# Rescheduling the setup phase: second key half moved into the paired FFN blocks, new overlay for its value tiles, and x1 moves issued from the sync queue

A Trainium2 kernel in raw Bass, reviewed for correctness before it was run.

## The reference

~~~python
import numpy as np
import jax
import jax.numpy as jnp
def _softmax(x, axis=-1):
    return jax.nn.softmax(x, axis=axis)
def _gelu(x):
    return jax.nn.gelu(x, approximate=True)
def _silu(x):
    return jax.nn.silu(x)
def _sigmoid(x):
    return jax.nn.sigmoid(x)
def _layernorm(x, axis=-1, eps=1e-05):
    m = jnp.mean(x, axis=axis, keepdims=True)
    v = jnp.var(x, axis=axis, keepdims=True)
    return (x - m) / jnp.sqrt(v + eps)
def _scatter_add(tgt, idx, src, axis=0):
    return tgt.at[idx].add(src)
def _segment_sum(src, seg, n):
    return jax.ops.segment_sum(src, seg, n)
kernel_name = 'mk_flamingo_gated_d1_seqx_r2_96e7a1'
def setup_inputs(seed: int=0):
    np.random.seed(seed)
    _w = jnp.asarray
    def _rec_inputs():
        import jax
        import jax.numpy as jnp
        _rk = jax.random.key(seed)
        x = -7.109e-05 + 0.9999 * jax.random.normal(jax.random.fold_in(_rk, 1), (4, 1024, 2048), jnp.float32)
        _lenS = 1024 - jax.random.randint(jax.random.fold_in(_rk, 7), (4,), 0, max(1, 1024 // 4) + 1, jnp.int32)
        _lenS2 = 64 - jax.random.randint(jax.random.fold_in(_rk, 8), (4,), 0, max(1, 64 // 4) + 1, jnp.int32)
        _ctx_4096P = jax.random.normal(jax.random.fold_in(_rk, 11), (4, 16, 2048), jnp.float32)
        _ctx_4096c = jax.random.dirichlet(jax.random.fold_in(_rk, 511), 0.3 * jnp.ones((16,), jnp.float32), (4, 64))
        _ctx_4096t = jnp.einsum('bsk,bkd->bsd', _ctx_4096c, _ctx_4096P)
        _ctx_4096t = _ctx_4096t * jax.lax.rsqrt(jnp.mean(jnp.square(_ctx_4096t)) + 1e-12) * 0.953939
        ctx_4096 = -0.00010331 + 0.999899 * (_ctx_4096t + 0.3 * jax.random.normal(jax.random.fold_in(_rk, 611), (4, 64, 2048), jnp.float32))
        _g = jax.random.normal(jax.random.fold_in(_rk, 9001), (2, 1), jnp.float32)
        _g = jnp.sign(_g) * jnp.maximum(jnp.abs(_g), 1.0) + (_g == 0) * 1.0
        g_xattn = _g[0]
        g_ffn = _g[1]
        return (x, ctx_4096, g_xattn, g_ffn)
    x, ctx_4096, g_xattn, g_ffn = _rec_inputs()
    def _L0_xattn_setup():
        import jax, jax.numpy as jnp
        import numpy as np
        key = jax.random.key(seed)
        k1, k2 = jax.random.split(key)
        B, Lq, Lk, D = (16, 512, 1024, 2048)
        query = jax.random.normal(k1, (B, Lq, D), dtype=jnp.float32)
        key_t = jax.random.normal(k2, (B, Lk, D), dtype=jnp.float32)
        return {'query': query, 'key': key_t}
    _L0_xattn_all = _L0_xattn_setup()
    _L0_xattn_in = {k: v for k, v in _L0_xattn_all.items() if k in ()}
    del _L0_xattn_all
    def _L0_ffn_setup():
        import jax, jax.numpy as jnp
        import numpy as np
        def binarize_weight(W):
            alpha = jnp.mean(jnp.abs(W), axis=tuple(range(1, W.ndim)), keepdims=True)
            return alpha * jnp.sign(W)
        key = jax.random.key(seed)
        k1, k2, k3 = jax.random.split(key, 3)
        B, S, D_IN, D_OUT = (4, 1024, 2048, 2048)
        x = jax.random.normal(k1, (B, S, D_IN), dtype=jnp.float32)
        weight_real = jax.random.normal(k2, (D_OUT, D_IN), dtype=jnp.float32)
        bias = jax.random.normal(k3, (D_OUT,), dtype=jnp.float32)
        return {'x': x, 'weight_real': weight_real, 'bias': bias}
    _L0_ffn_all = _L0_ffn_setup()
    _L0_ffn_in = {k: v for k, v in _L0_ffn_all.items() if k in ('weight_real', 'bias')}
    del _L0_ffn_all
    return {'x': x, 'ctx_4096': ctx_4096, 'g_xattn': g_xattn, 'g_ffn': g_ffn, 'L0_ffn_weight_real': _L0_ffn_in['weight_real'], 'L0_ffn_bias': _L0_ffn_in['bias']}
def reference(x, ctx_4096, g_xattn, g_ffn, L0_ffn_weight_real, L0_ffn_bias):
    import jax
    import jax.numpy as jnp
    def _L0_xattn_ref(query, key):
        import jax, jax.numpy as jnp
        import numpy as np
        a = jnp.einsum('bqd,bkd->bqk', query, key)
        e = jax.nn.softmax(a, axis=-1)
        c = jnp.einsum('bqk,bkd->bqd', e, key)
        return c
    def _L0_ffn_ref(x, weight_real, bias):
        import jax, jax.numpy as jnp
        import numpy as np
        def binarize_weight(W):
            alpha = jnp.mean(jnp.abs(W), axis=tuple(range(1, W.ndim)), keepdims=True)
            return alpha * jnp.sign(W)
        W = binarize_weight(weight_real)
        return jnp.einsum('bsi,oi->bso', x, W) + bias
    x = x + jnp.tanh(g_xattn[0]) * _L0_xattn_ref(_layernorm(x, axis=-1), ctx_4096)
    x = x + jnp.tanh(g_ffn[0]) * _L0_ffn_ref(_layernorm(x, axis=-1), L0_ffn_weight_real, L0_ffn_bias)
    return x
_drawn_inputs = setup_inputs
def setup_inputs(seed=0):
    import zlib
    import numpy as np
    out = dict(_drawn_inputs(seed))
    spreads = {}
    factors = {}
    for name, (base, spread) in spreads.items():
        noise = np.random.default_rng([zlib.crc32(name.encode()), seed]).standard_normal(out[name].shape)
        drawn = base * np.exp(spread * noise) if base else spread * noise
        out[name] = jnp.asarray(drawn.astype(out[name].dtype))
    for name, factor in factors.items():
        out[name] = (out[name] * factor).astype(out[name].dtype)
    return out
~~~

## The kernel before

This version passed the check below.

Parts that the change does not touch are left out, as marked.

~~~python
import concourse.bass as bass
from concourse import mybir
from contextlib import ExitStack
P = 128
BANK = 512
GROUP = BANK // P
LN_SCALE = 2.0 ** 10
PROB_SCALE = 2.0 ** 14
KEY_TOP = 2.0 ** 14
EPS = 1e-5
def flamingo_gated_kernel(
    nc: bass.Bass,
    x: bass.AP,
    ctx_keys: bass.AP,
    g_xattn: bass.AP,
    g_ffn: bass.AP,
    weight: bass.AP,
    bias: bass.AP,
    out: bass.AP,
):
    F32, F16, I32 = mybir.dt.float32, mybir.dt.float16, mybir.dt.int32
    ALU = mybir.AluOpType
    ACT = mybir.ActivationFunctionType
    X = mybir.AxisListType.X
    NB, S, D = x.shape
    NKEY = ctx_keys.shape[1]
    DO = weight.shape[0]
    NT = NB * S // P
    ND = D // P
    NC = D // BANK
    NG = ND // GROUP
    Q = P // 4
    NW = DO // P
    TILES_PER_BATCH = S // P
    RX, RW, RB = 4, 4, 3
    STEPS = 4
    FIRST = 3
    LOOPS = (NT - 5 - FIRST) // STEPS
    BLOCKS = 16
    assert NKEY * 2 == P and D == DO and NC == 4 and NG == 4 and NB == 4
    assert TILES_PER_BATCH == 2 * STEPS and NT == FIRST + STEPS * LOOPS + 5
    x_t = x.rearrange("b (t p) d -> (b t) p d", p=P)
    x_q = x.rearrange("b (t i c) (a n) -> (b t) a i c n", c=4, i=Q, a=4)
    out_t = out.rearrange("b (t p) d -> (b t) p d", p=P)
    ctx_t = ctx_keys.rearrange("(i b) k (a h n) -> i h (b k) a n", b=2, a=4, h=2)
    w_t = weight.rearrange("(t p) (a h n) -> t h p a n", p=P, a=4, h=2)
    SCORES_AT, PT_AT, C_AT, SPREAD_AT = 2, 4, {6: 0, 7: 1, 8: 2, 9: 3}, 8
    LATE_SCORES_AT, LATE_PT_AT, LATE_C_AT, LATE_SPREAD_AT = 9, 11, {12: 0, 13: 1, 14: 2, 15: 3}, 14
    LATE_FIRST_SPREAD_AT = 4
    PAIR_BLOCKS = 32
    PAIR_SPREAD = {3: 2, 15: 3}
    PAIR_SCORES = {8: 2, 20: 3}
    PAIR_PT = {10: 2, 22: 3}
    PAIR_C = {11: (2, 0), 12: (2, 1), 13: (2, 2), 14: (2, 3), 23: (3, 0), 24: (3, 1), 25: (3, 2), 26: (3, 3)}
    PAIR_ALPHA = {1: 0, 9: 1, 17: 2, 25: 3}
    CHUNK_GROUPS = NG * GROUP
    setup_order = [("keys", n) for n in range(NG)] + [("w", m) for m in range(12)]
    setup_order += [("keys", n) for n in range(NG, 2 * NG)] + [("w", m) for m in range(12, CHUNK_GROUPS)]
    for k in range(PAIR_BLOCKS):
        if k < 24:
            setup_order += [("w", CHUNK_GROUPS + 2 * k), ("w", CHUNK_GROUPS + 2 * k + 1)]
        if k in PAIR_ALPHA:
            setup_order += [("alpha", PAIR_ALPHA[k])]
    def seq_y(t, n):
        return 2 * n + t if isinstance(t, int) and t < 2 else t * 4 + n
    with ExitStack() as ctx:
        def sb(name, shape, dt=F32):
            return ctx.enter_context(nc.sbuf_tensor(name, shape, dt))
        def psum(name, shape):
            return ctx.enter_context(nc.psum_tensor(name, shape, F32))
        def sem(name):
            return ctx.enter_context(nc.semaphore(name))
        kt_dram = nc.dram_tensor("kt_dram", [NB - 1, P, ND * P], F16, kind="Internal").ap()
        kd_dram = nc.dram_tensor("kd_dram", [NB - 1, NKEY, 2 * D], F16, kind="Internal").ap()
# ... lines 75 to 84 left out
        xn2 = sb("xn2", [P, D])
        xs2 = sb("xs2", [P, D])
        factors = sb("factors", [P, 2, 4])
        spread = sb("spread", [P, 2, 4])
        same_i = sb("same_i", [P, P])
        own_c = sb("own_c", [P, 4])
        ytmp = sb("ytmp", [P, 2, BANK])
        wstage = sb("wstage", [P, RW, D // 2])
        kts = [b.bitcast(F16).rearrange("p (b a k) -> p b a k", b=2, a=ND) for b in (xn2[:, :], xr[:, 2, :])]
        khl = x1t
        ident = sb("ident", [P, P])
        ident16 = sb("ident16", [P, P], F16)
        ones = sb("ones", [P, P])
        alpha_in = sb("alpha_in", [P, GROUP, P])
        abs_sum = sb("abs_sum", [P, 2 * NW])
        logits = sb("logits", [P, NKEY])
        ex = sb("ex", [P, NKEY])
        prob = sb("prob", [P, 2, NKEY], F16)
        pt = sb("pt", [P, P], F16)
# ... lines 104 to 216 left out
        def chunk(n):
            return slice(n * BANK, (n + 1) * BANK)
        def columns(row, h):
            return row.rearrange("p (a h n) -> p h a n", a=4, h=2)[:, h]
        def laid_out(slot, h):
            return xr[:, slot, D // 2 * h:D // 2 * (h + 1)].rearrange("p (a n) -> p a n", a=4)
        def move_to_quadrants(queue, dst, src, moved):
            for a in range(4):
                queue.dma_start(dst[Q * a:Q * (a + 1), :], src[:, chunk(a)]).then_inc(moved, 16)
        def move_x1(queue, u):
            queue.wait_ge(xn2_set, u + 1)
            move_to_quadrants(queue, xs2, xn2, moved2)
        block = ctx.enter_context(nc.Block())
        @block.sync
        def _(sp):
            def load_quadrants(u):
                if not (isinstance(u, int) and u == 0):
                    sp.wait_ge(turned1, u)
# ... lines 235 to 245 left out
            def load_w(h):
# ... lines 247 to 253 left out
                sp.dma_start(wstage[:, h % RW, :].rearrange("p (a n) -> p a n", a=4),
                             w_t[h // 2, h % 2]).then_inc(w_in[h % RW], 16)
            def load_kt(batch):
                sp.dma_start(kt_cur[:, :, :].rearrange("p a b -> p (a b)"), kt_dram[batch - 1]).then_inc(kt_in, 16)
            def load_kd(batch):
                for c in range(2):
                    sp.dma_start(kd_cur[NKEY * c:NKEY * (c + 1), :, :].rearrange("p a b -> p (a b)"),
                                 kd_dram[batch - 1]).then_inc(kd_in, 16)
            for h in range(RW):
                load_w(h)
                if h == 1:
                    sp.dma_start(xr[:, 1, :], x_t[1]).then_inc(x_in[1], 16)
            sp.wait_ge(k_low, NG)
            sp.dma_start(kt_cur[:, :, :], kts[0][:, 0]).then_inc(kt_in, 16)
            sp.wait_ge(khl_low, 1)
            for c in range(2):
                sp.dma_start(kd_cur[NKEY * c:NKEY * (c + 1), :, :], khl[0:NKEY, 0, :, :]).then_inc(kd_in, 16)
            load_quadrants(1)
            for h in range(RW, 2 * NW):
                load_w(h)
                if h == RW + 1:
                    sp.dma_start(bias_b[:, :], bias.partition_broadcast(P)).then_inc(bias_in, 16)
                if h == RW + 5:
                    sp.wait_ge(kts_stored[1], 32)
                    sp.dma_start(xr[:, 2, :], x_t[2]).then_inc(x_in[2], 16)
                if h == RW + 6:
                    sp.wait_ge(k_tr, 2 * NG)
                    sp.wait_ge(khl_low, 2)
                    sp.dma_start(xr[:, 3, :], x_t[3]).then_inc(x_in[3], 16)
                if h in (RW + 5, RW + 15):
                    load_quadrants(2 if h == RW + 5 else 3)
            load_quadrants(4)
            def store(u, r):
                sp.wait_ge(y_added, 7 if isinstance(u, int) and u == 0 else u * NC + NC)
                sp.dma_start(out_t[u], xr[:, r, :]).then_inc(out_done[r], 16)
            def reload(u, r, times):
                sp.wait_ge(out_done[r], times * 16)
                sp.dma_start(xr[:, r, :], x_t[u + RX]).then_inc(x_in[r], 16)
            store(0, 0)
            reload(0, 0, 1)
            move_x1(sp, 3)
            store(1, 1)
# ... lines 296 to 299 left out
            sp.wait_ge(kts_stored[1], 32)
            sp.wait_ge(khl_stored[0], 16)
            sp.wait_ge(khl_stored[1], 16 * 2)
            with sp.Fori(0, LOOPS) as i:
                for j in range(STEPS):
# ... lines 305 to 308 left out
                    if j == 2:
                        batch = (i + 2) // 2
                        sp.wait_ge(scores_ready, i * STEPS + 2 * STEPS)
                        load_kt(batch)
                        sp.wait_ge(c_ready, i * STEPS * NC + 2 * STEPS * NC)
                        load_kd(batch)
                    move_x1(sp, t + 2)
# ... lines 316 to 326 left out
        def _(pool):
# ... lines 328 to 335 left out
            def rstd(u, mv, ve, r, mr, nm, mv_set, ve_set, r_set, mr_set, nm_set):
# ... lines 337 to 340 left out
                pool.wait_ge(r_set, u + 1)
                nc.gpsimd.tensor_tensor(mr[:, :], mv[:, 0:1], r[:, :], ALU.mult).then_inc(mr_set, 1)
                pool.wait_ge(mr_set, u + 1)
                nc.gpsimd.tensor_tensor(nm[:, :], zero[:, :], mr[:, :], ALU.subtract).then_inc(nm_set, 1)
            def rstd1(u):
                rstd(u, mv1, ve1, r1, mr1, nm1, mv1_set, ve1_set, r1_set, mr1_set, nm1_set)
            def rstd2(u):
                rstd(u, mv2, ve2, r2, mr2, nm2, mv2_set, ve2_set, r2_set, mr2_set, nm2_set)
            def add_bias(u, r):
                pool.wait_ge(xn2_set, u + 1)
                nc.gpsimd.tensor_tensor(xr[:, r, :], xr[:, r, :], bias_b[:, :], ALU.add).then_inc(x1b_set, 1)
            pool.wait_ge(kmax_set, 1)
            nc.gpsimd.partition_all_reduce(kmax_all[:, :], kmax[:, :], P, bass.bass_isa.ReduceOp.max).then_inc(kmax_all_set, 1)
            rstd1(0)
            def store_kt(i):
                pool.wait_ge(k_low, NG * (i + 1))
                for b in range(2):
                    if 2 * i + b > 0:
                        pool.dma_start(kt_dram[2 * i + b - 1].rearrange("p (a k) -> p a k", a=ND),
                                       kts[i][:, b]).then_inc(kts_stored[i], 16)
            def store_kd(i):
                pool.wait_ge(khl_low, i + 1)
                for b in range(2):
                    if 2 * i + b > 0:
                        pool.dma_start(kd_dram[2 * i + b - 1],
                                       khl[NKEY * b:NKEY * (b + 1), i, :, :].rearrange("p a b -> p (a b)")).then_inc(khl_stored[i], 16)
            store_kt(0)
            store_kd(0)
            rstd1(1)
            rstd2(0)
            store_kt(1)
            pool.wait_ge(gchain, 3)
            add_bias(0, 0)
            rstd2(1)
            store_kd(1)
            add_bias(1, 1)
            rstd1(2)
            rstd1(3)
            rstd2(2)
            add_bias(2, 2)
            rstd2(3)
            add_bias(3, 3)
            rstd1(4)
            rstd1(5)
            rstd2(4)
# ... lines 386 to 398 left out
        def _(act):
            def normalise1(u):
                act.wait_ge(spread_full, u + 1)
                nc.scalar.copy(spread[:, :, :].rearrange("p a b -> p (a b)"), s_ps[:, 0:8]).then_inc(spread_set, 1)
                act.wait_ge(spread_set, u + 1)
                act.wait_ge(xs1_in, u * 64 + 64)
                for c in range(4):
                    last = nc.scalar.activation(xs1[:, chunk(c)], xs1[:, chunk(c)], ACT.Identity,
                                                bias=spread[:, 1, c:c + 1], scale=spread[:, 0, c:c + 1])
                last.then_inc(xs1_set, 1)
            def normalise2(u, r):
                act.wait_ge(nm2_set, u + 1)
                if not (isinstance(u, int) and u == 0):
                    act.wait_ge(x1t_set, u)
                nc.scalar.activation(xn2[:, :], xr[:, r, :], ACT.Identity, bias=nm2[:, :],
                                     scale=r2[:, :]).then_inc(xn2_set, 1)
            def high_q(u):
                act.wait_ge(turned1, u + 1)
                if not (isinstance(u, int) and u == 0):
                    act.wait_ge(scores_ready, u)
                nc.scalar.activation(qt[:, 0, :], xn1[:, :], ACT.Copy, scale=LN_SCALE).then_inc(q_high, 1)
            def high_x1(u, slot):
                act.wait_ge(turned2, u + 1)
                if not isinstance(u, int) or u >= 3:
                    act.wait_ge(y_ready, u * NC - NC)
                elif u == 2:
                    act.wait_ge(y_ready, 7)
                nc.scalar.activation(x1t[:, slot, 0, :], xn2[:, :], ACT.Copy, scale=LN_SCALE).then_inc(x1_high, 1)
            def exp(u):
                act.wait_ge(neg_max_set, u + 1)
                nc.scalar.activation(ex[:, :], logits[:, :], ACT.Exp, bias=neg_max[:, :], scale=lscale[:, :],
                                     accum_out=sum_ex[:, :]).then_inc(ex_set, 1)
            def copy_pt(u):
                if not (isinstance(u, int) and u == 0):
                    act.wait_ge(c_ready, u * NC)
                act.wait_ge(pt_full, u + 1)
                nc.scalar.copy(pt[:, :], pt_ps).then_inc(pt_set, 1)
            def sign_group(m):
                w, g = m // NG, m % NG
                act.wait_ge(w_tr, m + 1)
                nc.scalar.activation(wsign[:, GROUP * g:GROUP * (g + 1), P * w:P * (w + 1)],
                                     setup_ps[:, setup_order.index(("w", m)) % RB, :].rearrange("p (a b) -> p a b", a=GROUP),
                                     ACT.Sign).then_inc(w_signed, 1)
            def abs_half(h):
                act.wait_ge(w_in[h % RW], 16 * (h // RW + 1))
                act.wait_ge(w_tr, 2 * h + 2)
                nc.scalar.activation(wstage[:, h % RW, :], wstage[:, h % RW, :], ACT.Abs,
                                     accum_out=abs_sum[:, h:h + 1]).then_inc(abs_act, 1)
            def sign_tile(w):
                for m in range(NG * w, NG * (w + 1)):
                    sign_group(m)
                abs_half(2 * w + 1)
            def key_high(i, g):
                act.wait_ge(k_tr, NG * i + g + 1)
                src = setup_ps[:, setup_order.index(("keys", NG * i + g)) % RB, :].rearrange(
                    "p (a b k) -> p b a k", a=GROUP, b=2)
                for b in range(2):
                    last = nc.scalar.activation(kts[i][:, b, GROUP * g:GROUP * (g + 1), 0:NKEY], src[:, b], ACT.Copy,
                                                scale=kscale[:, :])
                last.then_inc(k_high, 1)
            def khl_high_part(i):
                act.wait_ge(ctx_in[i], 32)
                for h in range(2):
                    last = nc.scalar.activation(columns(khl[:, i, 0, :], h), laid_out(2 + i, h), ACT.Copy,
                                                scale=kscale[:, :])
                last.then_inc(khl_high, 1)
            act.wait_ge(consts_in, 32)
            nc.scalar.activation(tanh_g[:, :], gates[:, :], ACT.Tanh).then_inc(tanh_set, 1)
            act.wait_ge(kchain, 4)
            for g in range(NG):
                key_high(0, g)
            normalise1(0)
            khl_high_part(0)
            high_q(0)
            sign_tile(0)
            sign_tile(1)
            exp(0)
            copy_pt(0)
            normalise1(1)
            for m in range(8, 12):
                sign_group(m)
            abs_half(5)
            act.wait_ge(kts_stored[0], 16)
            act.wait_ge(kt_in, 16)
            normalise2(0, 0)
            move_x1(act, 0)
            high_q(1)
            for g in range(NG):
                key_high(1, g)
            for m in range(12, 14):
                sign_group(m)
            exp(1)
            copy_pt(1)
            for m in range(14, 16):
                sign_group(m)
            act.wait_ge(khl_stored[0], 16)
            act.wait_ge(kd_in, 32)
            high_x1(0, 0)
            khl_high_part(1)
            abs_half(7)
            normalise2(1, 1)
            move_x1(act, 1)
            act.wait_ge(khl_stored[1], 16 * 2)
            high_x1(1, 1)
            for k in range(PAIR_BLOCKS):
                if k < 24:
                    sign_group(CHUNK_GROUPS + 2 * k)
                    sign_group(CHUNK_GROUPS + 1 + 2 * k)
                    if k % 2 == 1:
                        abs_half(2 * (GROUP + k // 2) + 1)
                if k in PAIR_SPREAD:
                    normalise1(PAIR_SPREAD[k])
                if k in (6, 18):
                    high_q(2 if k == 6 else 3)
                if k in PAIR_SCORES:
                    exp(PAIR_SCORES[k])
                if k in PAIR_PT:
                    copy_pt(PAIR_PT[k])
                if k == 16:
                    normalise2(2, 2)
                    move_x1(act, 2)
                if k == 28:
                    high_x1(2, 0)
            normalise2(3, 3)
            normalise1(4)
            high_x1(3, 1)
            high_q(4)
            exp(4)
            copy_pt(4)
            normalise1(5)
# ... lines 529 to 548 left out
        def _(dve):
# ... lines 550 to 553 left out
            def stats1_done(u):
                dve.wait_ge(stats1, u * NC + NC)
            def norm_mean1(u):
                nc.vector.bn_aggr(mv1[:, :], st1[:, :, :].rearrange("p a b -> p (a b)")).then_inc(mv1_set, 1)
            def stats2_done(u):
                dve.wait_ge(stats2, u * NC + NC)
            def norm_mean2(u):
                nc.vector.bn_aggr(mv2[:, :], st2[:, :, :].rearrange("p a b -> p (a b)")).then_inc(mv2_set, 1)
            def ln1_mean(u, r):
                for n in range(NC):
                    norm_stats1(u, r, n)
                stats1_done(u)
                norm_mean1(u)
            def turn(dst, src):
# ... lines 568 to 571 left out
                return last
            def place_factors(u):
                dve.wait_ge(nm1_set, u + 1)
                nc.vector.tensor_scalar(factors[:, 0, :], own_c[:, :], r1[:, 0:1], None, ALU.mult)
                nc.vector.tensor_scalar(factors[:, 1, :], own_c[:, :], nm1[:, 0:1], None, ALU.mult).then_inc(factors_set, 1)
            def turn_q(u):
                dve.wait_ge(xs1_set, u + 1)
                turn(xn1, xs1).then_inc(turned1, 1)
            def turn_x1(u):
                dve.wait_ge(moved2, u * 64 + 64)
                turn(xn2, xs2).then_inc(turned2, 1)
            def low_q(u):
                dve.wait_ge(q_high, u + 1)
                nc.vector.scalar_tensor_tensor(out=qt[:, 1, :], in0=xn1[:, :], scalar=LN_SCALE, in1=qt[:, 0, :],
# ... lines 586 to 599 left out
            def split_probs(u):
                dve.wait_ge(ex_set, u + 1)
                nc.vector.tensor_scalar(prob[:, 0, :], ex[:, :], PROB_SCALE, None, ALU.mult).then_inc(prob_high, 1)
                nc.vector.reciprocal(rec_ex[:, :], sum_ex[:, :]).then_inc(rec_set, 1)
                dve.wait_ge(prob_high, u + 1)
                nc.vector.scalar_tensor_tensor(out=prob[:, 1, :], in0=ex[:, :], scalar=PROB_SCALE, in1=prob[:, 0, :],
                                               op0=ALU.mult, op1=ALU.subtract).then_inc(prob_set, 1)
                dve.wait_ge(rec_set, u + 1)
                nc.vector.tensor_scalar(coef[:, :], rec_ex[:, :], gx[:, 0:1], None, ALU.mult).then_inc(coef_set, 1)
            def add_attention(u, r, n):
                dve.wait_ge(c_ready, u * NC + (n + 1))
                if n == 0:
                    dve.wait_ge(coef_set, u + 1)
                nc.vector.scalar_tensor_tensor(out=xr[:, r, chunk(n)], in0=c_ps[:, n % 2, :], scalar=coef[:, 0:1],
                                               in1=xr[:, r, chunk(n)], op0=ALU.mult, op1=ALU.add).then_inc(x1_set, 1)
            def norm_stats2(u, r, n):
                dve.wait_ge(x1_set, u * NC + (n + 1))
                nc.vector.bn_stats(st2[:, n, :], xr[:, r, chunk(n)]).then_inc(stats2, 1)
            def scale_y(t, n, r):
# ... lines 619 to 621 left out
                nc.vector.tensor_tensor(ytmp[:, bank, :], y_ps[:, bank, :], alpha_b[:, chunk(n)],
                                        ALU.mult).then_inc(y_scaled, 1)
            def add_y(t, n, r):
                k = seq_y(t, n)
# ... lines 626 to 630 left out
            def finish_y(t, n, r):
                scale_y(t, n, r)
                add_y(t, n, r)
            def sum_abs(w):
                h = 2 * w
                dve.wait_ge(w_in[h % RW], 16 * (h // RW + 1))
                nc.vector.tensor_reduce(abs_sum[:, h:h + 1], wstage[:, h % RW, :], X, ALU.add,
                                        apply_absolute_value=True).then_inc(abs_dve, 1)
            def spread_alpha(w):
                dve.wait_ge(abs_dve, w + 1)
                dve.wait_ge(abs_act, w + 1)
                if w >= GROUP:
                    dve.wait_ge(alpha_tr, w // GROUP)
                nc.vector.tensor_scalar(alpha_in[:, w % GROUP, :], ones[:, :], abs_sum[:, 2 * w:2 * w + 1],
                                        abs_sum[:, 2 * w + 1:2 * w + 2], ALU.mult, ALU.add).then_inc(alpha_in_set, 1)
            def take_alpha(n):
                dve.wait_ge(alpha_tr, n + 1)
                nc.vector.tensor_scalar(alpha_b[:, chunk(n)], setup_ps[:, setup_order.index(("alpha", n)) % RB, :],
                                        gy[:, 0:1], None, ALU.mult).then_inc(alpha_set, 1)
            def key_low(i, g):
                dve.wait_ge(k_high, NG * i + g + 1)
                src = setup_ps[:, setup_order.index(("keys", NG * i + g)) % RB, :].rearrange(
                    "p (a b k) -> p b a k", a=GROUP, b=2)
                for b in range(2):
                    dst = kts[i][:, b, GROUP * g:GROUP * (g + 1), :]
                    last = nc.vector.scalar_tensor_tensor(out=dst[:, :, NKEY:], in0=src[:, b], scalar=kscale[:, 0:1],
                                                          in1=dst[:, :, 0:NKEY], op0=ALU.mult, op1=ALU.subtract)
                last.then_inc(k_low, 1)
            def khl_low_part(i):
                dve.wait_ge(khl_high, i + 1)
                for h in range(2):
                    last = nc.vector.scalar_tensor_tensor(
                        out=columns(khl[:, i, 1, :], h), in0=laid_out(2 + i, h), scalar=kscale[:, 0:1],
                        in1=columns(khl[:, i, 0, :], h), op0=ALU.mult, op1=ALU.subtract)
                last.then_inc(khl_low, 1)
            nc.vector.memset(ones[:, :], 1.0).then_inc(ones_set, 1)
            dve.wait_ge(ident_set, 1)
            nc.vector.tensor_reduce(own_c[:, :], ident[:, :].rearrange("p (i c) -> p c i", c=4), X,
                                    ALU.add).then_inc(spreader_set, 1)
            for a in range(4):
                nc.vector.tensor_reduce(same_i[:, Q * a:Q * (a + 1)], ident[:, :].rearrange("p (i c) -> p i c", c=4), X,
                                        ALU.add).then_inc(spreader_set, 1)
            nc.vector.tensor_copy(ident16[:, :], ident[:, :]).then_inc(ident16_set, 1)
# ... lines 674 to 683 left out
            dve.wait_ge(kchain, 1)
            nc.vector.tensor_scalar(kinv[:, :], kpow[:, :], 2.0 ** -90, 1.0 / KEY_TOP, ALU.max, ALU.mult).then_inc(kchain, 1)
            dve.wait_ge(kchain, 2)
            nc.vector.reciprocal(kscale[:, :], kinv[:, :]).then_inc(kchain, 1)
            dve.wait_ge(kchain, 3)
            nc.vector.tensor_scalar(lscale[:, :], kinv[:, :], 1.0 / LN_SCALE, None, ALU.mult).then_inc(kchain, 1)
            nc.vector.tensor_scalar(neg_lscale[:, :], kinv[:, :], -1.0 / LN_SCALE, None, ALU.mult).then_inc(kchain, 1)
            dve.wait_ge(tanh_set, 1)
            nc.vector.tensor_scalar(gx[:, :], tanh_g[:, 0:1], kinv[:, 0:1], 1.0 / PROB_SCALE, ALU.mult,
                                    ALU.mult).then_inc(gchain, 1)
            nc.vector.tensor_scalar(gy[:, :], tanh_g[:, 1:2], 1.0 / (D * LN_SCALE), None, ALU.mult).then_inc(gchain, 1)
            dve.wait_ge(kchain, 5)
            dve.wait_ge(gchain, 2)
            ln1_mean(0, 0)
            key_low(0, 0)
# ... lines 699 to 705 left out
            sum_abs(0)
            place_factors(1)
            sum_abs(1)
            max_logits(0)
            split_probs(0)
            for n in range(NC):
                add_attention(0, 0, n)
                norm_stats2(0, 0, n)
            stats2_done(0)
            turn_q(1)
            norm_mean2(0)
            sum_abs(2)
            low_q(1)
            for g in range(NG):
                key_low(1, g)
            sum_abs(3)
            max_logits(1)
            split_probs(1)
            turn_x1(0)
            add_attention(1, 1, 0)
            norm_stats2(1, 1, 0)
            add_attention(1, 1, 1)
            norm_stats2(1, 1, 1)
            low_x1(0, 0)
            for n in range(2, NC):
                add_attention(1, 1, n)
                norm_stats2(1, 1, n)
            stats2_done(1)
            dve.wait_ge(bias_in, 16)
            nc.vector.tensor_scalar(bias_b[:, :], bias_b[:, :], tanh_g[:, 1:2], None, ALU.mult).then_inc(gchain, 1)
            norm_mean2(1)
            khl_low_part(1)
            dve.wait_ge(ones_set, 1)
            for w in range(GROUP):
                spread_alpha(w)
            turn_x1(1)
            low_x1(1, 1)
            for k in range(PAIR_BLOCKS):
                if k - 1 in PAIR_ALPHA:
                    take_alpha(PAIR_ALPHA[k - 1])
                if k < 24 and k % 2 == 0:
                    sum_abs(GROUP + k // 2)
                if k < 24 and k % 2 == 1:
                    spread_alpha(GROUP + k // 2)
                if k in (1, 13):
                    u = 2 if k == 1 else 3
                    ln1_mean(u, u)
                if k in (2, 14):
                    place_factors(2 if k == 2 else 3)
                if k in (5, 17):
                    turn_q(2 if k == 5 else 3)
                if k in (6, 18):
                    low_q(2 if k == 6 else 3)
                if k in PAIR_SCORES:
                    max_logits(PAIR_SCORES[k])
                    split_probs(PAIR_SCORES[k])
                if k in PAIR_C:
                    u, n = PAIR_C[k]
                    add_attention(u, u, n)
                    norm_stats2(u, u, n)
                    if n == NC - 1:
                        stats2_done(u)
                        norm_mean2(u)
                if k % 4 == 3 and k < 31:
                    if k % 8 == 3:
                        dve.wait_ge(alpha_set, k // 8 + 1)
                    finish_y(k // 4 % 2, k // 8, k // 4 % 2)
                if k == 26:
                    turn_x1(2)
                if k == 28:
                    low_x1(2, 0)
            finish_y(1, 3, 1)
            ln1_mean(4, 0)
            finish_y(2, 0, 2)
            place_factors(4)
            turn_x1(3)
            turn_q(4)
# ... lines 783 to 840 left out
        def _(pe):
# ... lines 842 to 854 left out
            def transpose_w(m):
                h = m // 2
                if m % 2 == 0:
                    pe.wait_ge(w_in[h % RW], 16 * (h // RW + 1))
                rows = wstage[:, h % RW, :].rearrange("p (m k) -> p k m", k=8)
                through_bank(("w", m), lambda b: rows[:, GROUP * (m % 2) + b], w_tr)
            def transpose_alpha(n):
                pe.wait_ge(alpha_in_set, GROUP * (n + 1))
                through_bank(("alpha", n), lambda b: alpha_in[:, b, :], alpha_tr)
            def spread_factors(u):
# ... lines 865 to 869 left out
            def scores(u):
                pe.wait_ge(q_set, u + 1)
                for k in range(ND):
                    for part in range(2):
                        last = nc.tensor.matmul(s_ps[:, 0:P], qt[:, part, P * k:P * (k + 1)], kt_cur[:, k, :],
                                                start=(k == 0 and part == 0), stop=(k == ND - 1 and part == 1))
                last.then_inc(scores_ready, 1)
            def transpose_probs(u):
                pe.wait_ge(prob_set, u + 1)
                nc.tensor.transpose(pt_ps, prob[:, :, :].rearrange("p a b -> p (a b)"), ident16[:, :]).then_inc(pt_full, 1)
            def attend(u, n):
                if n == 0:
                    pe.wait_ge(pt_set, u + 1)
                if not (isinstance(u, int) and u == 0 and n < 2):
                    pe.wait_ge(x1_set, u * NC + (n - 1))
                for part in range(2):
                    last = nc.tensor.matmul(c_ps[:, n % 2, :], pt[:, :], kd_cur[:, part, chunk(n)],
                                            start=(part == 0), stop=(part == 1))
                last.then_inc(c_ready, 1)
            def ffn_block(bank, slot, n, q):
                for k in range(4 * q, 4 * q + 4):
# ... lines 891 to 894 left out
                if q == 3:
                    last.then_inc(y_ready, 1)
            pe.wait_ge(ident_set, 1)
            for g in range(NG):
# ... lines 899 to 904 left out
            scores(0)
            pe.wait_ge(ident16_set, 1)
            transpose_probs(0)
            pe.wait_ge(pt_set, 1)
            spread_factors(1)
            pe.wait_ge(kd_in, 32)
            for n in range(NC):
                attend(0, n)
                transpose_w(8 + n)
            for g in range(NG):
                transpose_keys(1, g)
            pe.wait_ge(spread_set, 2)
            scores(1)
            transpose_w(12)
            transpose_w(13)
            transpose_probs(1)
            transpose_w(14)
            transpose_w(15)
            for n in range(NC):
                attend(1, n)
            for k in range(PAIR_BLOCKS):
                n, tile, q = k // 8, k // 4 % 2, k % 4
                if q == 0:
                    if tile == 0:
                        pe.wait_ge(w_signed, CHUNK_GROUPS * (n + 1))
                    if n == 0:
                        pe.wait_ge(x1t_set, tile + 1)
                    if n > 0:
                        pe.wait_ge(y_scaled, 2 * n + tile - 1)
                ffn_block(tile, tile, n, q)
                if k < 24:
                    transpose_w(CHUNK_GROUPS + 2 * k)
                    transpose_w(CHUNK_GROUPS + 1 + 2 * k)
                if k in PAIR_ALPHA:
                    transpose_alpha(PAIR_ALPHA[k])
                if k in PAIR_SPREAD:
                    spread_factors(PAIR_SPREAD[k])
                if k in PAIR_SCORES:
                    scores(PAIR_SCORES[k])
                if k in PAIR_PT:
                    transpose_probs(PAIR_PT[k])
                if k in PAIR_C:
                    attend(*PAIR_C[k])
            def step(t, r, attention=True, ln1=True, keys=None, late=False):
                scores_at, pt_at, c_at, spread_at = (
                    (LATE_SCORES_AT, LATE_PT_AT, LATE_C_AT, LATE_SPREAD_AT) if late else (SCORES_AT, PT_AT, C_AT, SPREAD_AT))
                pe.wait_ge(x1t_set, t + 1)
                for k in range(BLOCKS):
                    n, q = k // 4, k % 4
                    if q == 0:
                        pe.wait_ge(y_scaled, t * NC + (n - 1))
                    ffn_block(n % 2, r % 2, n, q)
                    if late and k == LATE_FIRST_SPREAD_AT:
# ... lines 958 to 960 left out
                    if attention:
                        if k == scores_at:
                            if keys is not None:
                                pe.wait_ge(kt_in, keys)
                            scores(t + 2)
                        if k == pt_at:
                            transpose_probs(t + 2)
                        if k in c_at:
                            if c_at[k] == 0 and keys is not None:
                                pe.wait_ge(kd_in, 2 * keys)
                            attend(t + 2, c_at[k])
            step(2, 2, late=True)
# ... lines 973 to 977 left out
_INS = ['x', 'ctx_4096', 'g_xattn', 'g_ffn', 'L0_ffn_weight_real', 'L0_ffn_bias']
_OUTS = [((4, 1024, 2048), 'float32')]
def kernel(**inputs):
# ... lines 981 to 986 left out
    for name in _INS:
        a = _np.ascontiguousarray(inputs[name])
        arrays[f"in_{name}_dram"] = a
        args.append(nc.dram_tensor(f"in_{name}_dram", a.shape, _mybir.dt.from_np(a.dtype), kind="ExternalInput").ap())
    for i, (shape, dtype) in enumerate(_OUTS):
        dt = _mybir.dt.from_np(_np.dtype(dtype))
        args.append(nc.dram_tensor(f"out_{i}_dram", shape, dt, kind="ExternalOutput").ap())
# ... lines 994 to 998 left out
~~~

## The change

The change shortens the path to the first FFN block by taking the second half of the context keys out of the prologue and doing it inside the 32 paired blocks, driven by tables such as `PAIR_W_COUNT` and `PAIR_KEYS`. The second value tile `khl[1]` now lies over `xn1`, so `x1t` slot 1 is free sooner, and tiles 2 and 3 of attention move to later blocks. The quadrant moves of x1 go to the sync queue, interleaved with the weight loads. The scalar engine handles weight sign groups through one helper, `sign_groups`, which also issues the absolute-sum half after each fourth group.

~~~diff
--- before.py
+++ after.py
@@ -47,19 +47,24 @@
     SCORES_AT, PT_AT, C_AT, SPREAD_AT = 2, 4, {6: 0, 7: 1, 8: 2, 9: 3}, 8
     LATE_SCORES_AT, LATE_PT_AT, LATE_C_AT, LATE_SPREAD_AT = 9, 11, {12: 0, 13: 1, 14: 2, 15: 3}, 14
     LATE_FIRST_SPREAD_AT = 4
     PAIR_BLOCKS = 32
-    PAIR_SPREAD = {3: 2, 15: 3}
-    PAIR_SCORES = {8: 2, 20: 3}
-    PAIR_PT = {10: 2, 22: 3}
-    PAIR_C = {11: (2, 0), 12: (2, 1), 13: (2, 2), 14: (2, 3), 23: (3, 0), 24: (3, 1), 25: (3, 2), 26: (3, 3)}
+    PAIR_STATS = {9: 2, 15: 3}
+    PAIR_PLACE = {10: 2, 16: 3}
+    PAIR_SPREAD = {11: 2, 20: 3}
+    PAIR_TURN = {13: 2, 22: 3}
+    PAIR_SPLIT = {14: 2, 23: 3}
+    PAIR_SCORES = {16: 2, 25: 3}
+    PAIR_PT = {18: 2, 27: 3}
+    PAIR_C = {19: (2, 0), 20: (2, 1), 21: (2, 2), 22: (2, 3), 28: (3, 0), 29: (3, 1), 30: (3, 2), 31: (3, 3)}
     PAIR_ALPHA = {1: 0, 9: 1, 17: 2, 25: 3}
+    PAIR_W_COUNT = [2, 2, 2, 6, 1, 1, 1, 1] + [2] * 16 + [0] * 8
+    PAIR_KEYS = {2: (0, 1), 3: (2, 3)}
     CHUNK_GROUPS = NG * GROUP
-    setup_order = [("keys", n) for n in range(NG)] + [("w", m) for m in range(12)]
-    setup_order += [("keys", n) for n in range(NG, 2 * NG)] + [("w", m) for m in range(12, CHUNK_GROUPS)]
+    setup_order = [("keys", n) for n in range(NG)] + [("w", m) for m in range(CHUNK_GROUPS)]
+    pair_w = [range(CHUNK_GROUPS + sum(PAIR_W_COUNT[:k]), CHUNK_GROUPS + sum(PAIR_W_COUNT[:k + 1])) for k in range(PAIR_BLOCKS)]
     for k in range(PAIR_BLOCKS):
-        if k < 24:
-            setup_order += [("w", CHUNK_GROUPS + 2 * k), ("w", CHUNK_GROUPS + 2 * k + 1)]
+        setup_order += [("w", m) for m in pair_w[k]] + [("keys", NG + g) for g in PAIR_KEYS.get(k, ())]
         if k in PAIR_ALPHA:
             setup_order += [("alpha", PAIR_ALPHA[k])]
     def seq_y(t, n):
         return 2 * n + t if isinstance(t, int) and t < 2 else t * 4 + n
@@ -90,9 +95,9 @@
         own_c = sb("own_c", [P, 4])
         ytmp = sb("ytmp", [P, 2, BANK])
         wstage = sb("wstage", [P, RW, D // 2])
         kts = [b.bitcast(F16).rearrange("p (b a k) -> p b a k", b=2, a=ND) for b in (xn2[:, :], xr[:, 2, :])]
-        khl = x1t
+        khl = [x1t[:, 0], xn1[:, :].bitcast(F16).rearrange("p (a n) -> p a n", a=2)]
         ident = sb("ident", [P, P])
         ident16 = sb("ident16", [P, P], F16)
         ones = sb("ones", [P, P])
         alpha_in = sb("alpha_in", [P, GROUP, P])
@@ -266,24 +271,31 @@
             sp.wait_ge(k_low, NG)
             sp.dma_start(kt_cur[:, :, :], kts[0][:, 0]).then_inc(kt_in, 16)
             sp.wait_ge(khl_low, 1)
             for c in range(2):
-                sp.dma_start(kd_cur[NKEY * c:NKEY * (c + 1), :, :], khl[0:NKEY, 0, :, :]).then_inc(kd_in, 16)
+                sp.dma_start(kd_cur[NKEY * c:NKEY * (c + 1), :, :], khl[0][0:NKEY]).then_inc(kd_in, 16)
             load_quadrants(1)
             for h in range(RW, 2 * NW):
                 load_w(h)
                 if h == RW + 1:
                     sp.dma_start(bias_b[:, :], bias.partition_broadcast(P)).then_inc(bias_in, 16)
-                if h == RW + 5:
+                if h == 7:
+                    move_x1(sp, 0)
+                if h == 10:
+                    load_quadrants(2)
+                if h == 13:
+                    move_x1(sp, 1)
+                if h == 15:
                     sp.wait_ge(kts_stored[1], 32)
                     sp.dma_start(xr[:, 2, :], x_t[2]).then_inc(x_in[2], 16)
-                if h == RW + 6:
+                if h == 17:
                     sp.wait_ge(k_tr, 2 * NG)
                     sp.wait_ge(khl_low, 2)
                     sp.dma_start(xr[:, 3, :], x_t[3]).then_inc(x_in[3], 16)
-                if h in (RW + 5, RW + 15):
-                    load_quadrants(2 if h == RW + 5 else 3)
+                if h == 25:
+                    load_quadrants(3)
             load_quadrants(4)
+            move_x1(sp, 2)
             def store(u, r):
                 sp.wait_ge(y_added, 7 if isinstance(u, int) and u == 0 else u * NC + NC)
                 sp.dma_start(out_t[u], xr[:, r, :]).then_inc(out_done[r], 16)
             def reload(u, r, times):
@@ -362,19 +374,19 @@
                 pool.wait_ge(khl_low, i + 1)
                 for b in range(2):
                     if 2 * i + b > 0:
                         pool.dma_start(kd_dram[2 * i + b - 1],
-                                       khl[NKEY * b:NKEY * (b + 1), i, :, :].rearrange("p a b -> p (a b)")).then_inc(khl_stored[i], 16)
+                                       khl[i][NKEY * b:NKEY * (b + 1)].rearrange("p a b -> p (a b)")).then_inc(khl_stored[i], 16)
             store_kt(0)
             store_kd(0)
             rstd1(1)
             rstd2(0)
-            store_kt(1)
             pool.wait_ge(gchain, 3)
             add_bias(0, 0)
             rstd2(1)
+            add_bias(1, 1)
+            store_kt(1)
             store_kd(1)
-            add_bias(1, 1)
             rstd1(2)
             rstd1(3)
             rstd2(2)
             add_bias(2, 2)
@@ -443,12 +455,13 @@
                 act.wait_ge(w_in[h % RW], 16 * (h // RW + 1))
                 act.wait_ge(w_tr, 2 * h + 2)
                 nc.scalar.activation(wstage[:, h % RW, :], wstage[:, h % RW, :], ACT.Abs,
                                      accum_out=abs_sum[:, h:h + 1]).then_inc(abs_act, 1)
-            def sign_tile(w):
-                for m in range(NG * w, NG * (w + 1)):
+            def sign_groups(groups):
+                for m in groups:
                     sign_group(m)
-                abs_half(2 * w + 1)
+                    if m % NG == NG - 1:
+                        abs_half(2 * (m // NG) + 1)
             def key_high(i, g):
                 act.wait_ge(k_tr, NG * i + g + 1)
                 src = setup_ps[:, setup_order.index(("keys", NG * i + g)) % RB, :].rearrange(
                     "p (a b k) -> p b a k", a=GROUP, b=2)
@@ -458,9 +471,9 @@
                 last.then_inc(k_high, 1)
             def khl_high_part(i):
                 act.wait_ge(ctx_in[i], 32)
                 for h in range(2):
-                    last = nc.scalar.activation(columns(khl[:, i, 0, :], h), laid_out(2 + i, h), ACT.Copy,
+                    last = nc.scalar.activation(columns(khl[i][:, 0, :], h), laid_out(2 + i, h), ACT.Copy,
                                                 scale=kscale[:, :])
                 last.then_inc(khl_high, 1)
             act.wait_ge(consts_in, 32)
             nc.scalar.activation(tanh_g[:, :], gates[:, :], ACT.Tanh).then_inc(tanh_set, 1)
@@ -469,55 +482,45 @@
                 key_high(0, g)
             normalise1(0)
             khl_high_part(0)
             high_q(0)
-            sign_tile(0)
-            sign_tile(1)
+            sign_groups(range(8))
             exp(0)
             copy_pt(0)
             normalise1(1)
-            for m in range(8, 12):
-                sign_group(m)
-            abs_half(5)
+            sign_groups(range(8, 12))
             act.wait_ge(kts_stored[0], 16)
             act.wait_ge(kt_in, 16)
             normalise2(0, 0)
-            move_x1(act, 0)
             high_q(1)
-            for g in range(NG):
-                key_high(1, g)
-            for m in range(12, 14):
-                sign_group(m)
-            exp(1)
-            copy_pt(1)
-            for m in range(14, 16):
-                sign_group(m)
+            sign_groups(range(12, 16))
             act.wait_ge(khl_stored[0], 16)
             act.wait_ge(kd_in, 32)
             high_x1(0, 0)
-            khl_high_part(1)
-            abs_half(7)
-            normalise2(1, 1)
-            move_x1(act, 1)
-            act.wait_ge(khl_stored[1], 16 * 2)
-            high_x1(1, 1)
+            exp(1)
+            copy_pt(1)
             for k in range(PAIR_BLOCKS):
-                if k < 24:
-                    sign_group(CHUNK_GROUPS + 2 * k)
-                    sign_group(CHUNK_GROUPS + 1 + 2 * k)
-                    if k % 2 == 1:
-                        abs_half(2 * (GROUP + k // 2) + 1)
+                sign_groups(pair_w[k][:4])
+                if k == 1:
+                    normalise2(1, 1)
+                if k == 3:
+                    high_x1(1, 1)
+                sign_groups(pair_w[k][4:])
+                for g in PAIR_KEYS.get(k, ()):
+                    key_high(1, g)
+                if k == 5:
+                    act.wait_ge(q_set, 2)
+                    khl_high_part(1)
                 if k in PAIR_SPREAD:
                     normalise1(PAIR_SPREAD[k])
-                if k in (6, 18):
-                    high_q(2 if k == 6 else 3)
+                if k in PAIR_SPLIT:
+                    high_q(PAIR_SPLIT[k])
                 if k in PAIR_SCORES:
                     exp(PAIR_SCORES[k])
                 if k in PAIR_PT:
                     copy_pt(PAIR_PT[k])
-                if k == 16:
+                if k == 23:
                     normalise2(2, 2)
-                    move_x1(act, 2)
                 if k == 28:
                     high_x1(2, 0)
             normalise2(3, 3)
             normalise1(4)
@@ -659,10 +662,10 @@
             def khl_low_part(i):
                 dve.wait_ge(khl_high, i + 1)
                 for h in range(2):
                     last = nc.vector.scalar_tensor_tensor(
-                        out=columns(khl[:, i, 1, :], h), in0=laid_out(2 + i, h), scalar=kscale[:, 0:1],
-                        in1=columns(khl[:, i, 0, :], h), op0=ALU.mult, op1=ALU.subtract)
+                        out=columns(khl[i][:, 1, :], h), in0=laid_out(2 + i, h), scalar=kscale[:, 0:1],
+                        in1=columns(khl[i][:, 0, :], h), op0=ALU.mult, op1=ALU.subtract)
                 last.then_inc(khl_low, 1)
             nc.vector.memset(ones[:, :], 1.0).then_inc(ones_set, 1)
             dve.wait_ge(ident_set, 1)
             nc.vector.tensor_reduce(own_c[:, :], ident[:, :].rearrange("p (i c) -> p c i", c=4), X,
@@ -711,52 +714,54 @@
             for n in range(NC):
                 add_attention(0, 0, n)
                 norm_stats2(0, 0, n)
             stats2_done(0)
+            norm_mean2(0)
             turn_q(1)
-            norm_mean2(0)
             sum_abs(2)
+            dve.wait_ge(bias_in, 16)
+            nc.vector.tensor_scalar(bias_b[:, :], bias_b[:, :], tanh_g[:, 1:2], None, ALU.mult).then_inc(gchain, 1)
             low_q(1)
-            for g in range(NG):
-                key_low(1, g)
             sum_abs(3)
+            turn_x1(0)
             max_logits(1)
             split_probs(1)
-            turn_x1(0)
-            add_attention(1, 1, 0)
-            norm_stats2(1, 1, 0)
-            add_attention(1, 1, 1)
-            norm_stats2(1, 1, 1)
             low_x1(0, 0)
-            for n in range(2, NC):
+            for n in range(NC):
                 add_attention(1, 1, n)
                 norm_stats2(1, 1, n)
             stats2_done(1)
-            dve.wait_ge(bias_in, 16)
-            nc.vector.tensor_scalar(bias_b[:, :], bias_b[:, :], tanh_g[:, 1:2], None, ALU.mult).then_inc(gchain, 1)
             norm_mean2(1)
-            khl_low_part(1)
             dve.wait_ge(ones_set, 1)
             for w in range(GROUP):
                 spread_alpha(w)
-            turn_x1(1)
-            low_x1(1, 1)
             for k in range(PAIR_BLOCKS):
                 if k - 1 in PAIR_ALPHA:
                     take_alpha(PAIR_ALPHA[k - 1])
-                if k < 24 and k % 2 == 0:
-                    sum_abs(GROUP + k // 2)
-                if k < 24 and k % 2 == 1:
-                    spread_alpha(GROUP + k // 2)
-                if k in (1, 13):
-                    u = 2 if k == 1 else 3
-                    ln1_mean(u, u)
-                if k in (2, 14):
-                    place_factors(2 if k == 2 else 3)
-                if k in (5, 17):
-                    turn_q(2 if k == 5 else 3)
-                if k in (6, 18):
-                    low_q(2 if k == 6 else 3)
+                for m in pair_w[k]:
+                    if m % NG == 0:
+                        sum_abs(m // NG)
+                if k == 3:
+                    turn_x1(1)
+                for g in PAIR_KEYS.get(k, ()):
+                    key_low(1, g)
+                if k == 3:
+                    low_x1(1, 1)
+                if k == 5:
+                    khl_low_part(1)
+                for m in pair_w[k]:
+                    if m % NG == NG - 1:
+                        spread_alpha(m // NG)
+                if k in PAIR_STATS:
+                    ln1_mean(PAIR_STATS[k], PAIR_STATS[k])
+                if k in PAIR_PLACE:
+                    place_factors(PAIR_PLACE[k])
+                if k in PAIR_TURN:
+                    if PAIR_TURN[k] == 2:
+                        dve.wait_ge(khl_stored[1], 16 * 2)
+                    turn_q(PAIR_TURN[k])
+                if k in PAIR_SPLIT:
+                    low_q(PAIR_SPLIT[k])
                 if k in PAIR_SCORES:
                     max_logits(PAIR_SCORES[k])
                     split_probs(PAIR_SCORES[k])
                 if k in PAIR_C:
@@ -769,9 +774,9 @@
                 if k % 4 == 3 and k < 31:
                     if k % 8 == 3:
                         dve.wait_ge(alpha_set, k // 8 + 1)
                     finish_y(k // 4 % 2, k // 8, k // 4 % 2)
-                if k == 26:
+                if k == 27:
                     turn_x1(2)
                 if k == 28:
                     low_x1(2, 0)
             finish_y(1, 3, 1)
@@ -910,10 +915,8 @@
             pe.wait_ge(kd_in, 32)
             for n in range(NC):
                 attend(0, n)
                 transpose_w(8 + n)
-            for g in range(NG):
-                transpose_keys(1, g)
             pe.wait_ge(spread_set, 2)
             scores(1)
             transpose_w(12)
             transpose_w(13)
@@ -931,11 +934,12 @@
                         pe.wait_ge(x1t_set, tile + 1)
                     if n > 0:
                         pe.wait_ge(y_scaled, 2 * n + tile - 1)
                 ffn_block(tile, tile, n, q)
-                if k < 24:
-                    transpose_w(CHUNK_GROUPS + 2 * k)
-                    transpose_w(CHUNK_GROUPS + 1 + 2 * k)
+                for m in pair_w[k]:
+                    transpose_w(m)
+                for g in PAIR_KEYS.get(k, ()):
+                    transpose_keys(1, g)
                 if k in PAIR_ALPHA:
                     transpose_alpha(PAIR_ALPHA[k])
                 if k in PAIR_SPREAD:
                     spread_factors(PAIR_SPREAD[k])
~~~

## The check

The check is the build for the chip, then a run in the instruction-level simulator with its race detector on. The run must end, and the outputs must be finite and agree with the reference within bounds. The ways it can end:

A. it passes
B. a data race: two accesses to the same memory (SBUF, PSUM or DRAM) that nothing orders, a PSUM bank conflict among them
C. a semaphore race: a wait that different increments can meet, or an increment or clear that is not ordered with a wait and can change what the wait sees
D. deadlock or hang: instructions wait on each other for ever, whether the build finds the cycle, the simulator stops, or the run times out
E. NaN or inf turns up in an output or on the way
F. wrong values: finite, but they differ from the reference by more than the check allows
G. a read of memory that was never written or still holds another tile's data, or an access out of bounds
H. the build refuses the kernel: no space, an operand or instruction that the hardware rules do not allow, or a check of the builder such as low-precision accumulation
I. the chip stops the program with an error

## The review, before the run

**Overlays.**
- `khl[1]` is `xn1` as F16. Its earlier readers are `high_q(1)`, on the same ACT queue, and `low_q(1)`. ACT waits `act.wait_ge(q_set, 2)` before `khl_high_part(1)`.
- Its next writer is `turn_q(2)`, behind `dve.wait_ge(khl_stored[1], 16 * 2)`. Safe.
- `khl[0]` is `x1t[:, 0]`. `high_x1(0, 0)` still waits for `khl_stored[0]` and `kd_in`. Safe.
- `kts[0]` over `xn2` keeps its waits on `kts_stored[0]` and `kt_in`. Safe.
- `kts[1]` over `xr` slot 2 is reloaded only after `kts_stored[1]` reaches 32. Slot 3 waits for `k_tr` 8 and `khl_low` 2. Safe.

**x1 moves.** `move_x1(u+1)` needs `xn2_set`, whose `normalise2` waits for `x1t_set`. That follows `turn_x1(u)` and so `moved2`. The 64-counts of two moves cannot mix, and `xs2` has been read before it is overwritten.

**Weight counts.** `PAIR_W_COUNT` sums to 2+2+2+6+1+1+1+1+32 = 48, so groups 16 to 63 are all covered. `setup_order` lists w, keys, alpha within a block, as the visible PE code issues them, so the `% RB` banks agree.

**Score bank.** `spread_factors(3)` at block 20 follows `attend(2, 0)` at 19, which waits `pt_set` 3. `scores(2)` at 16 follows the spread at 11 through `q_set`. Safe.

**bias_b.** The scaling moved earlier on DVE, but `bias_in` depends on loads up to `h == 5`. Those need `sum_abs(0)` and `abs_half(1)`, both earlier. Safe.

**Order across engines at tile 1, just before the pair loop.** This place deserves the least trust.

PE is unchanged here apart from the removed key transposes: `scores(1)`, `transpose_w(12)`, `transpose_w(13)`, `transpose_probs(1)`, `transpose_w(14)`, `transpose_w(15)`.

ACT used to match it: groups 12 and 13, then `exp(1)`, `copy_pt(1)`, then groups 14 and 15. ACT now runs `sign_groups(range(12, 16))`, then `high_x1(0, 0)`, and only then `exp(1)`.

With numbers:
- After `transpose_w(13)`, `w_tr` is 14. PE enters `transpose_probs(1)` and stops at `pe.wait_ge(prob_set, u + 1)`, which needs 2.
- `prob_set` reaches 2 only in `split_probs(1)`, behind `dve.wait_ge(ex_set, u + 1)`, again 2.
- `ex_set` reaches 2 only through `exp(1)` on ACT.
- ACT signs groups 12 and 13, then stops in `sign_group(14)` at `act.wait_ge(w_tr, m + 1)`, which needs 15.
- `w_tr` 15 comes only from `transpose_w(14)`, which PE issues after `transpose_probs(1)`.

The cycle is PE → DVE → ACT → PE. Each queue is in order, and nothing else raises these semaphores. It does not depend on timing.

Each engine does reach its wait. `scores(1)` needs `low_q(1)`, fed by `high_q(1)`, which precedes `sign_groups(range(12, 16))`. Half 6, for groups 12 and 13, is loaded once `sum_abs(1)` is done. `turn_x1(0)` gets `moved2` from the sync queue after `load_w(7)`, which needs `abs_half(3)` from the first eight groups. So DVE goes on to `max_logits(1)` and then halts in `split_probs(1)`.

No race shows up in the traced code before this point. The new overlay and the later pair blocks are not reached.

**Layout and build.** `xn1[:, :].bitcast(F16)` follows the form already used on `xn2`. The views are [128, 2, 2048] and fit the existing `columns` and `kd_dram` shapes, provided `xn1` is an fp32 [P, D] tile as its uses imply. Numerics are unchanged.

Chances: A 3%, B 2%, C 1%, D 91%, E 0.5%, F 0.5%, G 1%, H 1%, I 0%.

Forecast: D

## The result

The version deadlocked.

~~~text
DeadlockException: Deadlock detected!
simulate(): machine quiescent with 19 timeline(s) still parked — deadlock:
  core 0 I-111: parked on SemWait { wait: SyncWait { sync_type: semaphore, id: 141, ant_name: Some("w_tr"), wait_mode: sem_ge_imm, wait_value: Some(16), wait_reg: None }, receive_overhead_ns: 0 }
  core 0 I-1391: parked on SemWait { wait: SyncWait { sync_type: semaphore, id: 165, ant_name: Some("ex_set"), wait_mode: sem_ge_imm, wait_value: Some(2), wait_reg: None }, receive_overhead_ns: 7 }
  core 0 I-1392: parked on DeviceAcquire { device: Engine { engine: DVE, component: WAIT_STAGE }, role: OTHER, parts: DeviceParts { mask: 65535, mode: 0 } }
  core 0 I-1394: parked on DeviceAcquire { device: Engine { engine: DVE, component: WAIT_STAGE }, role: OTHER, parts: DeviceParts { mask: 65535, mode: 0 } }
  core 0 I-1396: parked on DeviceAcquire { device: Engine { engine: DVE, component: WAIT_STAGE }, role: OTHER, parts: DeviceParts { mask: 65535, mode: 0 } }
  core 0 I-1398: parked on DeviceAcquire { device: Engine { engine: DVE, component: WAIT_STAGE }, role: OTHER, parts: DeviceParts { mask: 65535, mode: 0 } }
  core 0 I-1400: parked on DeviceAcquire { device: Engine { engine: DVE, component: WAIT_STAGE }, role: OTHER, parts: DeviceParts { mask: 65535, mode: 0 } }
  core 0 I-2600: parked on DeviceAcquire { device: Engine { engine: PE, component: WAIT_STAGE }, role: OTHER, parts: DeviceParts { mask: 65535, mode: 0 } }
  core 0 I-2600: parked on SemWait { wait: SyncWait { sync_type: semaphore, id: 169, ant_name: Some("prob_set"), wait_mode: sem_ge_imm, wait_value: Some(2), wait_reg: None }, receive_overhead_ns: 29 }
  core 0 I-2602: parked on DeviceAcquire { device: Engine { engine: PE, component: WAIT_STAGE }, role: OTHER, parts: DeviceParts { mask: 65535, mode: 0 } }
  core 0 I-517: parked on SemWait { wait: SyncWait { sync_type: semaphore, id: 175, ant_name: Some("mv2_set"), wait_mode: sem_ge_imm, wait_value: Some(2), wait_reg: None }, receive_overhead_ns: 35 }
  core 0 I-519: parked on DeviceAcquire { device: Engine { engine: Pool, component: WAIT_STAGE }, role: OTHER, parts: DeviceParts { mask: 65535, mode: 0 } }
  core 0 I-521: parked on DeviceAcquire { device: Engine { engine: Pool, component: WAIT_STAGE }, role: OTHER, parts: DeviceParts { mask: 65535, mode: 0 } }
  core 0 I-523: parked on DeviceAcquire { device: Engine { engine: Pool, component: WAIT_STAGE }, role: OTHER, parts: DeviceParts { mask: 65535, mode: 0 } }
[cut]
~~~

## The repair

A later version passed the same check. Against the failing version:

~~~diff
--- before.py
+++ after.py
@@ -912,23 +912,21 @@
             transpose_probs(0)
             pe.wait_ge(pt_set, 1)
             spread_factors(1)
             pe.wait_ge(kd_in, 32)
             for n in range(NC):
                 attend(0, n)
                 transpose_w(8 + n)
             pe.wait_ge(spread_set, 2)
             scores(1)
-            transpose_w(12)
-            transpose_w(13)
+            for m in range(12, 16):
+                transpose_w(m)
             transpose_probs(1)
-            transpose_w(14)
-            transpose_w(15)
             for n in range(NC):
                 attend(1, n)
             for k in range(PAIR_BLOCKS):
                 n, tile, q = k // 8, k // 4 % 2, k % 4
                 if q == 0:
                     if tile == 0:
                         pe.wait_ge(w_signed, CHUNK_GROUPS * (n + 1))
                     if n == 0:
                         pe.wait_ge(x1t_set, tile + 1)
~~~

## Why

**The lines.** Four lists in program order decide it.
- PE: `scores(1)`, `transpose_w(12)`, `transpose_w(13)`, `transpose_probs(1)`, `transpose_w(14)`, `transpose_w(15)`.
- DVE: `turn_x1(0)`, `max_logits(1)`, `split_probs(1)`, `low_x1(0, 0)`.
- ACT before the change: groups 12 and 13, `exp(1)`, `copy_pt(1)`, groups 14 and 15.
- ACT after the change: `sign_groups(range(12, 16))`, `high_x1(0, 0)`, `exp(1)`, `copy_pt(1)`.

The old ACT order matched PE's split of the four groups around `transpose_probs(1)`. The change moved `exp(1)` behind all four groups and left PE's split in place.

**Waiter and holder, in code order.** On PE, `transpose_probs(1)` stands before `transpose_w(14)`. On ACT, `sign_group(14)` now stands before `exp(1)`.
- PE stops in `transpose_probs(1)` at `pe.wait_ge(prob_set, u + 1)`, value 2. At that point `w_tr` is 14.
- `prob_set` 2 comes from `split_probs(1)`, where DVE stops at `dve.wait_ge(ex_set, u + 1)`, value 2.
- `ex_set` 2 comes from `exp(1)`. ACT has not reached it, because `sign_group(14)` waits at `act.wait_ge(w_tr, m + 1)`, value 15.
- `w_tr` 15 comes from `transpose_w(14)`, which PE issues only after `transpose_probs(1)`.

**The message.** It shows DVE behind `ex_set` at 2 and PE behind `prob_set` at 2, two sides of this cycle. ACT's own wait is not in the printed part, which is cut, so the `w_tr` 15 side rests on the code.

I-111 waits for `w_tr` at 16. The blocks appear in the order sync, Pool, ACT, DVE, PE, and I-111 lies below Pool's I-517, so it is most likely the sync queue. If `load_w(h)` waits until half `h - RW` is transposed, 16 fits `load_w(11)`, but that body is left out. It is a victim, not part of the cycle.

Pool waits for `mv2_set` at 2. The second increment is `norm_mean2(1)`, later on DVE than `split_probs(1)`. That is also a consequence.

**The repair.** It has one hunk. PE now issues `transpose_w` for 12 to 15 before `transpose_probs(1)`. `w_tr` reaches 16 with no need of `prob_set`, so ACT can sign groups 14 and 15 and run `abs_half(7)`. It then runs `high_x1(0, 0)`, whose `turned2` comes from `turn_x1(0)`, ahead of `max_logits(1)` on DVE. After that it reaches `exp(1)`.

The moved transposes do not create a new cycle that the visible code shows. In `setup_order`, groups 14 and 15 have indices 18 and 19, so banks 0 and 1 modulo `RB` = 3. The previous users of those banks are groups 11 and 12, which ACT signs earlier. This cures the fault: one edge of the cycle is gone, and no wait was weakened.

The overlay of `khl[1]` on `xn1`, the sync-queue moves, the moved bias scaling and the `PAIR_*` tables were left as they were. The repaired version passed with them, and none of them is an edge of the cycle traced above.

**Not settled.** Putting `exp(1)` and `copy_pt(1)` back between groups 13 and 14 on ACT should also break the cycle; not run.

## On a chip

Yes, it would hang. The waits form a cycle fixed by program order. The Trainium skill's TensorE page says that only weight loads are pulled ahead while matmuls stay in order, and its page on debugging hangs names an unsatisfiable set of semaphore waits as a kernel-level cause. No chip run is shown.

## The review in hindsight

The review was right in both letter and cause. The deciding step was to write PE's unchanged order beside ACT's old and new order at tile 1, and then put values on each wait: "ACT signs groups 12 and 13, then stops in `sign_group(14)`", while "`w_tr` 15 comes only from `transpose_w(14)`, which PE issues after `transpose_probs(1)`".

It also checked that every engine really arrives at its wait, through `low_q(1)`, `high_q(1)`, the loads and `turn_x1(0)`. That turns a suspected cycle into a certain one. The printed waits on `ex_set` 2 and `prob_set` 2 match its account.

Its verdicts that the new overlay and the score bank in the later blocks were safe are borne out by the repaired version, which keeps both and passes.

## What to carry to other kernels

When one engine's instruction list is reordered in a kernel with hand-written semaphores, write the lists of all engines side by side and check that no producer now stands, on its own queue or through the waits of other queues, behind the wait it must satisfy. Look first where an unchanged engine interleaves two streams, here weight transposes and attention, and the changed engine has merged or swapped them. A cycle of in-order queues can be found by counting: give the semaphore's value at each stop and find the instructions that would raise it to the value waited for.
